# Longer early phase with uneven table-write groups, a 20-slot row ring, and the duplicate-check buffers folded into the staging rows

A Trainium2 kernel in raw Bass, reviewed for correctness before it was run.

## The reference

~~~python
import numpy as np
import jax
import jax.numpy as jnp
def _softmax(x, axis=-1):
    return jax.nn.softmax(x, axis=axis)
def _gelu(x):
    return jax.nn.gelu(x, approximate=True)
def _silu(x):
    return jax.nn.silu(x)
def _sigmoid(x):
    return jax.nn.sigmoid(x)
def _layernorm(x, axis=-1, eps=1e-05):
    m = jnp.mean(x, axis=axis, keepdims=True)
    v = jnp.var(x, axis=axis, keepdims=True)
    return (x - m) / jnp.sqrt(v + eps)
def _scatter_add(tgt, idx, src, axis=0):
    return tgt.at[idx].add(src)
def _segment_sum(src, seg, n):
    return jax.ops.segment_sum(src, seg, n)
kernel_name = 'mk_gnn_preln_d1_gnn_r64_d58f80'
def setup_inputs(seed: int=0):
    np.random.seed(seed)
    _w = jnp.asarray
    def _rec_inputs():
        import jax
        import jax.numpy as jnp
        _gk = jax.random.key(seed)
        x = -0.000202 + 1 * jax.random.normal(jax.random.fold_in(_gk, 1), (100000, 256), jnp.float32)
        src = jax.random.randint(jax.random.fold_in(_gk, 2), (25000,), 0, 100000, jnp.int32)
        dst = jax.random.randint(jax.random.fold_in(_gk, 3), (25000,), 0, 100000, jnp.int32)
        _o = jnp.argsort(dst, stable=True)
        src = src[_o]
        dst = dst[_o]
        edge_attr_64 = -5.3897e-05 + 0.999841 * jax.random.normal(jax.random.fold_in(_gk, 12), (25000, 64), jnp.float32)
        edge_weight1 = jax.random.uniform(jax.random.fold_in(_gk, 13), (25000, 1), jnp.float32, 0.0, 0.999998)
        return (x, src, dst, edge_attr_64, edge_weight1)
    x, src, dst, edge_attr_64, edge_weight1 = _rec_inputs()
    def _L0_gnn_setup():
        import jax, jax.numpy as jnp
        import numpy as np
        LOG2 = float(np.log(2.0))
        def ssp(x):
            return jax.nn.softplus(x) - LOG2
        N_ATOMS, N_EDGES, N_HF, N_RBF = (25000, 6250, 256, 64)
        key = jax.random.key(seed)
        ks = jax.random.split(key, 16)
        s = 1.0 / np.sqrt(N_HF)
        sr = 1.0 / np.sqrt(N_RBF)
        return {'x': jax.random.normal(ks[0], (N_ATOMS, N_HF), jnp.float32), 'rbf': jax.random.normal(ks[1], (N_EDGES, N_RBF), jnp.float32), 'dist_cut': jax.random.uniform(ks[2], (N_EDGES, 1), jnp.float32), 'idx_i': jax.random.randint(ks[3], (N_EDGES,), 0, N_ATOMS), 'idx_j': jax.random.randint(ks[4], (N_EDGES,), 0, N_ATOMS), 'W_in2f': jax.random.normal(ks[5], (N_HF, N_HF), jnp.float32) * s, 'Wf1': jax.random.normal(ks[6], (N_RBF, N_HF), jnp.float32) * sr, 'bf1': jnp.zeros((N_HF,), jnp.float32), 'Wf2': jax.random.normal(ks[7], (N_HF, N_HF), jnp.float32) * s, 'bf2': jnp.zeros((N_HF,), jnp.float32), 'Wo1': jax.random.normal(ks[8], (N_HF, N_HF), jnp.float32) * s, 'bo1': jnp.zeros((N_HF,), jnp.float32), 'Wo2': jax.random.normal(ks[9], (N_HF, N_HF), jnp.float32) * s, 'bo2': jnp.zeros((N_HF,), jnp.float32)}
    _L0_gnn_all = _L0_gnn_setup()
    _L0_gnn_in = {k: v for k, v in _L0_gnn_all.items() if k in ('W_in2f', 'Wf1', 'bf1', 'Wf2', 'bf2', 'Wo1', 'bo1', 'Wo2', 'bo2')}
    del _L0_gnn_all
    return {'x': x, 'src': src, 'dst': dst, 'edge_attr_64': edge_attr_64, 'edge_weight1': edge_weight1, 'L0_gnn_W_in2f': _L0_gnn_in['W_in2f'], 'L0_gnn_Wf1': _L0_gnn_in['Wf1'], 'L0_gnn_bf1': _L0_gnn_in['bf1'], 'L0_gnn_Wf2': _L0_gnn_in['Wf2'], 'L0_gnn_bf2': _L0_gnn_in['bf2'], 'L0_gnn_Wo1': _L0_gnn_in['Wo1'], 'L0_gnn_bo1': _L0_gnn_in['bo1'], 'L0_gnn_Wo2': _L0_gnn_in['Wo2'], 'L0_gnn_bo2': _L0_gnn_in['bo2']}
def reference(x, src, dst, edge_attr_64, edge_weight1, L0_gnn_W_in2f, L0_gnn_Wf1, L0_gnn_bf1, L0_gnn_Wf2, L0_gnn_bf2, L0_gnn_Wo1, L0_gnn_bo1, L0_gnn_Wo2, L0_gnn_bo2):
    import jax
    import jax.numpy as jnp
    def _L0_gnn_ref(x, rbf, dist_cut, idx_i, idx_j, W_in2f, Wf1, bf1, Wf2, bf2, Wo1, bo1, Wo2, bo2):
        import jax, jax.numpy as jnp
        import numpy as np
        LOG2 = float(np.log(2.0))
        def ssp(x):
            return jax.nn.softplus(x) - LOG2
        N_ATOMS, N_EDGES, N_HF, N_RBF = (25000, 6250, 256, 64)
        n_atoms = x.shape[0]
        h = x @ W_in2f
        Wij = ssp(rbf @ Wf1 + bf1) @ Wf2 + bf2
        Wij = Wij * dist_cut
        x_ij = h[idx_j] * Wij
        m = jax.ops.segment_sum(x_ij, idx_i, num_segments=n_atoms)
        m = ssp(m @ Wo1 + bo1) @ Wo2 + bo2
        return x + m
    h = jnp.maximum(_layernorm(x, axis=-1), 0.0)
    x = x + _L0_gnn_ref(h, edge_attr_64, edge_weight1, src, dst, L0_gnn_W_in2f, L0_gnn_Wf1, L0_gnn_bf1, L0_gnn_Wf2, L0_gnn_bf2, L0_gnn_Wo1, L0_gnn_bo1, L0_gnn_Wo2, L0_gnn_bo2)
    return x
_drawn_inputs = setup_inputs
def setup_inputs(seed=0):
    import zlib
    import numpy as np
    out = dict(_drawn_inputs(seed))
    spreads = {'L0_gnn_bf1': (0.0, 0.8),
     'L0_gnn_bf2': (0.0, 0.8),
     'L0_gnn_bo1': (0.0, 0.268),
     'L0_gnn_bo2': (0.0, 0.1)}
    factors = {'edge_weight1': 3.077}
    for name, (base, spread) in spreads.items():
        noise = np.random.default_rng([zlib.crc32(name.encode()), seed]).standard_normal(out[name].shape)
        drawn = base * np.exp(spread * noise) if base else spread * noise
        out[name] = jnp.asarray(drawn.astype(out[name].dtype))
    for name, factor in factors.items():
        out[name] = (out[name] * factor).astype(out[name].dtype)
    return out
~~~

## The kernel before

This version passed the check below.

Parts that the change does not touch are left out, as marked.

~~~python
import math
from contextlib import ExitStack
import concourse.bass as bass
from concourse import mybir
P = 128
ATOMS, EDGES, F, R = 100000, 25000, 256, 64
KC = F // P
JT = 4
QE = JT * P
QUADS = -(-EDGES // QE)
TILES = QUADS * JT
PAD_EDGES = QUADS * QE
GA = 8
GR = GA * P
GROUPS = -(-ATOMS // GR)
OVERLAP = GROUPS * GR - ATOMS
RING = 16
WRITE_QUADS = 3
EARLY = QUADS // WRITE_QUADS
TABLE_TRASH = -(-(ATOMS + 1) // P) * P
TABLE_ROWS = TABLE_TRASH + QE
SUM_TRASH = PAD_EDGES
ZERO_A = 16
ZERO_QUADS = 14
SUM_ROWS = ZERO_QUADS * ZERO_A * P
OUT_TRASH = TABLE_TRASH
OUT_ROWS = OUT_TRASH + 2 * QE
LOG2 = math.log(2.0)
EPS = 1e-5
EXP_CAP = 2.0 ** 60
assert GROUPS == 2 * QUADS and SUM_ROWS >= SUM_TRASH + QE and ZERO_QUADS <= EARLY
assert QUADS == WRITE_QUADS * EARLY + 1 and EARLY % 2 == 0 and QUADS % 2 == 1
def build(nc, x, src_cols, src_rows, dst_cols, attr_t, weight_cols, w_in, wf1, bf1, wf2, bf2, wo1, bo1, wo2, bo2, out):
    f32, i32 = mybir.dt.float32, mybir.dt.int32
    ALU, ACT = mybir.AluOpType, mybir.ActivationFunctionType
    ctx = ExitStack()
    with ctx:
        def sb(name, shape, dt=f32):
            return ctx.enter_context(nc.sbuf_tensor(name, shape, dt))
        def ps(name):
            return ctx.enter_context(nc.psum_tensor(name, [P, KC, QE], f32))
        def sem(name):
            return ctx.enter_context(nc.semaphore(name))
        def sems(name, n):
            return [sem(f"{name}{i}") for i in range(n)]
        table = nc.dram_tensor("rep_table", (TABLE_ROWS, 1), i32, kind="Internal").ap()
        sums = nc.dram_tensor("segment_sums", (SUM_ROWS, F), f32, kind="Internal").ap()
        xs = sb("xs", [P, 4, GA, F])
        hs = sb("hs", [P, 2, GA, F])
        ring = sb("ring", [P, RING, JT, F])
        row_now = sb("row_now", [P, 3, JT, F])
        xg = sb("xg", [P, 2, JT, F])
        h_rows = sb("h_rows", [P, JT, F])
        attr = sb("attr", [R, 2, QE])
        src_row = sb("src_row", [P, 2, QE], i32)
        h_t = sb("h_t", [P, KC, QE])
        soft = sb("soft", [P, KC, QE])
        msg = sb("msg", [P, KC, QE])
        y_rows = sb("y_rows", [P, JT, F])
        same = sb("same", [P, JT, QE])
        pre_row = sb("pre_row", [P, 3, QE], i32)
        hits = sb("hits", [P, 2, JT * (JT + 1) // 2 * P], mybir.dt.bfloat16)
        w_in_s = sb("w_in_s", [P, KC, F])
        wf1_s = sb("wf1_s", [R, F])
        wf2_s = sb("wf2_s", [P, KC, F])
        wo1_s = sb("wo1_s", [P, KC, F])
        wo2_s = sb("wo2_s", [P, KC, F])
        bf1_c = sb("bf1_c", [P, KC])
# ... lines 69 to 74 left out
        lone_row = sb("lone_row", [P, F])
        bo2_row = y_rows[:, 2]
        lone_hi, lone_mid = hits[:, 0, 0:F], hits[:, 0, F:2 * F]
        lone_rest, lone_low = msg[:, 0, 0:F], msg[:, 0, F:2 * F]
        lone_sum = msg[:, 1, 0:F]
        ident = sb("ident", [P, P])
        earlier = sb("earlier", [P, JT, P])
        bf16 = mybir.dt.bfloat16
        all_ones = sb("all_ones", [P, P], bf16)
        lone_parts = sb("lone_parts", [P, 2, F], bf16)
        ones = y_rows[:, 3, 0:P]
        zeros = sb("zeros", [P, F])
        neg_log2 = sb("neg_log2", [P, 1])
        eps_col = sb("eps_col", [P, 1])
        src_i = sb("src_i", [P, TILES], i32)
        dst_i = sb("dst_i", [P, TILES], i32)
        src_f = sb("src_f", [P, TILES])
        weight = sb("weight", [P, TILES])
        edge_i = sb("edge_i", [P, TILES], i32)
        trash_i = sb("trash_i", [P, JT * 2], i32)
        table_idx = sb("table_idx", [P, TILES], i32)
        spare_table = sb("spare_table", [P, TILES], i32)
        spare_less_src = sb("spare_less_src", [P, TILES])
        spare_sum = sb("spare_sum", [P, TILES], i32)
# ... lines 99 to 108 left out
        NS = 2 * GA + JT
# ... lines 110 to 198 left out
        def _(sp):
            def load(n, dst, source):
                sp.dma_start(dst, source).then_inc(weights_in[n], 16)
            def row_of(q):
                return src_rows[bass.ds(q, 1), :].partition_broadcast(P)
            def load_pre(n, k):
                sp.dma_start(pre_row[:, k], row_of(n)).then_inc(pre_loaded[k], 16)
            def by_chunk(w):
                return w.rearrange("(k p) f -> p k f", p=P)
# ... lines 208 to 216 left out
            for g in range(2):
                sp.dma_start(xs[:, g], group_rows(x, group_base(g))).then_inc(x_loaded[g], 16)
            load(8, bf1_c[:, :], bf1)
            load(3, wf1_s[:, :], wf1)
            for q in range(2):
                sp.dma_start(attr[:, q], attr_t[:, bass.ts(q, QE)]).then_inc(attr_loaded[q], 16)
                sp.dma_start(src_row[:, q], row_of(q)).then_inc(row_loaded[q], 16)
            load(2, weight[:, :], weight_cols)
            load(4, w_in_s[:, :, :], by_chunk(w_in))
            load(6, wo1_s[:, :, :], by_chunk(wo1))
            for g in range(2, 4):
                sp.dma_start(xs[:, g], group_rows(x, group_base(g))).then_inc(x_loaded[g], 16)
            sp.wait_ge(zero_made, 1)
            def body(q, s, zero=False, pre=0):
                static = isinstance(q, int)
                if zero:
                    sp.dma_start(sums[bass.ds(q * (ZERO_A * P), ZERO_A * P), :].rearrange("(p a) f -> p a f", a=ZERO_A),
                                 zeros[:, :].unsqueeze(1).broadcast_to([P, ZERO_A, F])).then_inc(sums_zeroed, 16)
                for h in range(2):
                    sp.wait_ge(half_summed, q * 4 + 2 * h + 2)
                    if static and q == 0 and h == 1:
                        sp.wait_ge(out_stored[0], 16)
                    sp.dma_start(group_rows(out, group_base(q * 2 + h)), hs[:, h]).then_inc(out_stored[h], 16)
                    if not static or q < QUADS - 2:
                        sp.dma_start(xs[:, 2 * s + h], group_rows(x, group_base(q * 2 + h + 4))
                                     ).then_inc(x_loaded[2 * s + h], 16)
                    if h == 0:
                        if not static or q < QUADS - 2:
                            sp.wait_ge(filt1_done, q + 1)
                            sp.dma_start(attr[:, s], attr_t[:, bass.ds((q + 2) * QE, QE)]).then_inc(attr_loaded[s], 16)
                        if not static or 0 < q < QUADS - 1:
                            sp.wait_ge(same_ready, q)
                            sp.dma_start(src_row[:, 1 - s], row_of(q + 1)).then_inc(row_loaded[1 - s], 16)
                        for k in range(pre):
                            sp.wait_ge(pre_used, (q + 1) * WRITE_QUADS + k + 1)
                            load_pre((q + 2) * WRITE_QUADS + k, k)
            for k in range(WRITE_QUADS):
                sp.wait_ge(pre_used, k + 1)
                load_pre(WRITE_QUADS + k, k)
            body(0, 0, True, WRITE_QUADS)
            body(1, 1, True, WRITE_QUADS)
            sp.dma_start(out[ATOMS:OUT_ROWS, :].rearrange("(p a) f -> p a f", a=(OUT_ROWS - ATOMS) // 112),
                         zeros[0:112, :].unsqueeze(1).broadcast_to([112, (OUT_ROWS - ATOMS) // 112, F])
                         ).then_inc(trash_zeroed, 16)
            with sp.Fori(1, ZERO_QUADS // 2) as r:
                body(r * 2, 0, True, WRITE_QUADS)
                body(r * 2 + 1, 1, True, WRITE_QUADS)
            body(14, 0, False, 1)
            body(15, 1)
            with sp.Fori(EARLY // 2, 23) as r:
                body(r * 2, 0)
                body(r * 2 + 1, 1)
            body(46, 0)
            body(47, 1)
            body(48, 0)
            sp.wait_ge(added, 16 * TILES)
            def load_sums(q, s, wait=True):
                if wait:
                    sp.wait_ge(f_transposed, q - 1)
                sp.dma_start(ring[:, s], sums[bass.ds(q * QE, QE), :].rearrange("(p j) f -> p j f", j=JT)
                             ).then_inc(sum_loaded[s], 16)
            load_sums(0, 0, False)
            load_sums(1, 1, False)
            with sp.Fori(1, QUADS // 2) as r:
                load_sums(r * 2, 0)
                load_sums(r * 2 + 1, 1)
            load_sums(QUADS - 1, 0)
        @block.gpsimd
        def _(pool):
            pool.memset(all_ones[:, :], 1.0).then_inc(ident_step, 1)
            pool.memset(ident[:, :], 0.0).then_inc(ident_step, 1)
            pool.memset(earlier[:, :, :], 1.0).then_inc(ident_step, 1)
            pool.iota(edge_i[:, :], [[QE, QUADS], [1, JT]], base=0, channel_multiplier=JT).then_inc(iota_made, 1)
            pool.iota(trash_i[:, :], [[P, 2 * JT]], base=OUT_TRASH, channel_multiplier=1).then_inc(iota_made, 1)
            pool.iota(spare_table[:, :], [[0, QUADS], [P, JT]], base=TABLE_TRASH, channel_multiplier=1).then_inc(iota_made, 1)
            pool.iota(spare_sum[:, :], [[-QE, QUADS], [P - 1, JT]], base=SUM_TRASH, channel_multiplier=1 - JT
                      ).then_inc(iota_made, 1)
            pool.wait_ge(ident_step, 3)
            pool.affine_select(out=ident[:, :], in_=ident[:, :], compare_op=ALU.not_equal, fill=1.0, base=0,
                               pattern=[[-1, P]], channel_multiplier=1).then_inc(const_made, 1)
# ... lines 297 to 301 left out
            def wait_alone(sem, value):
                pool.wait_ge(sem, value)
                pool.sem_inc(pool_waits, 1)
            def gather(idx, s, j):
                pool.indirect_dma_start(xg[:, s, j], None, x[:, :], at(idx)).then_inc(gathered[s], 16)
            def write_table(n, s, k):
                if not (isinstance(n, int) and n == 0):
                    wait_alone(table_written, n * (16 * JT))
                for j in range(JT):
                    c = k * JT + j
                    pool.indirect_dma_start(table[:, :], at(idx_now[:, s, c:c + 1]), val_now[:, s, c:c + 1], None
                                            ).then_inc(table_written, 16)
            def look(idx, k):
                for j in range(JT):
# ... lines 316 to 320 left out
            def add_rows(n, k, times):
                if not (isinstance(n, int) and n == 0):
                    wait_alone(added, n * (16 * JT))
                wait_alone(looked[k], times * (16 * JT))
                wait_alone(rows_staged, n + 1)
                for j in range(JT):
                    pool.indirect_dma_start(sums[:, :], at(rep_now[:, k, j:j + 1]), row_now[:, k, j], None,
                                            compute_op=ALU.add).then_inc(added, 16)
            def gather_pair(q, s, b):
                if b == 0:
                    wait_alone(edges_normed, q + 1)
                for j in (2 * b, 2 * b + 1):
                    gather(dst_now[:, s, j:j + 1], s, j)
            pool.wait_ge(weights_in[1], 16)
            for q in range(2):
                for j in range(JT):
                    gather(dst_i[:, q * JT + j:q * JT + j + 1], q, j)
            def early(q, s):
                wait_alone(staged, q + 1)
                write_table(q * 3, s, 0)
                gather_pair(q, s, 0)
                write_table(q * 3 + 1, s, 1)
                gather_pair(q, s, 1)
                write_table(q * 3 + 2, s, 2)
            early(0, 0)
            early(1, 1)
            with pool.Fori(1, EARLY // 2) as r:
                early(r * 2, 0)
                early(r * 2 + 1, 1)
            pool.wait_ge(staged, EARLY + 1)
            write_table(QUADS - 1, 0, 0)
            gather_pair(EARLY, 0, 0)
            gather_pair(EARLY, 0, 1)
            pool.wait_ge(table_written, 16 * TILES)
            for k in range(3):
                look(table_idx[:, k * JT:(k + 1) * JT], k)
            pool.wait_ge(sums_zeroed, 16 * ZERO_QUADS)
            add_rows(0, 0, 1)
            def unit(n, k, times, more=True):
                add_rows(n, k, times)
                if more:
                    look_again(n + 2, (k + 2) % 3)
            def fetch(q, s):
                wait_alone(staged, q + 1)
                gather_pair(q, s, 0)
                gather_pair(q, s, 1)
            fetch(17, 1)
            unit(1, 1, 1)
            unit(2, 2, 1)
            with pool.Fori(9, 22) as r:
                fetch(r * 2, 0)
                unit(r * 3 - 24, 0, r - 7)
                fetch(r * 2 + 1, 1)
                unit(r * 3 - 23, 1, r - 7)
                unit(r * 3 - 22, 2, r - 7)
            for q in (44, 45, 46):
                fetch(q, q % 2)
                unit(q - 2, (q - 2) % 3, (q - 2) // 3 + 1)
            for n in range(45, QUADS):
                unit(n, n % 3, n // 3 + 1, n < QUADS - 2)
            pool.wait_ge(out_idx_made, 1)
            for h in range(2):
                pool.wait_ge(out_stored[h], 16 * QUADS)
            pool.wait_ge(trash_zeroed, 16)
            def add_out(q, s, wait=True):
                wait_alone(f_rows, q + 1)
                if wait:
                    wait_alone(out_added[s], (q - s) * 32)
                for j in range(JT):
                    pool.indirect_dma_start(out[:, :], at(dst_now[:, s, j:j + 1]), ring[:, 4 + s, j], None,
                                            compute_op=ALU.add).then_inc(out_added[s], 16)
            add_out(0, 0, False)
            add_out(1, 1, False)
            with pool.Fori(1, QUADS // 2) as r:
                add_out(r * 2, 0)
                add_out(r * 2 + 1, 1)
            add_out(QUADS - 1, 0)
            pool.wait_ge(out_added[0], 64 * (QUADS // 2 + 1))
            pool.wait_ge(out_added[1], 64 * (QUADS // 2))
        @block.scalar
        def _(act):
# ... lines 402 to 411 left out
            seed(1)
            def stage_rows(n, k):
                act.wait_ge(rows_ready, n + 1)
                if not (isinstance(n, int) and n < 3):
                    act.wait_ge(added, (n - 2) * (16 * JT))
                act.activation(row_now[:, k], ring[:, bass.ds(n % RING, 1)].squeeze(1), ACT.Copy
                               ).then_inc(rows_staged, 1)
            def keep_rows(q, slot):
                act.wait_ge(merged, q + 1)
                dst = ring[:, bass.ds(slot, 1)].rearrange("p o j f -> p (o j f)")
                for k in range(KC):
                    ins = act.activation(dst[:, bass.ts(k, QE)], ps_f[:, k], ACT.Copy)
                ins.then_inc(rows_ready, 1)
            def copy_y(q):
                act.wait_ge(y_done, q + 1)
                if not (isinstance(q, int) and q == 0):
# ... lines 428 to 431 left out
                ins.then_inc(y_ready, 1)
            def copy_proj(q):
                act.wait_ge(proj_done, q + 1)
                if not (isinstance(q, int) and q == 0):
# ... lines 436 to 438 left out
                ins.then_inc(proj_ready, 1)
            def body(q, s, slot=None, stage=(), last=False):
                static = isinstance(q, int)
                def norm_stream(half):
# ... lines 443 to 474 left out
                act.activation(flat(soft[:, :, :]), flat(soft[:, :, :]), ACT.Ln, bias=1.0).then_inc(log_done, 1)
                if not (static and q == 0):
                    copy_y(q - 1)
                act.wait_ge(transposed, q + 1)
                if not (static and q == 0):
                    act.wait_ge(proj_done, q)
                for k in range(KC):
                    ins = act.activation(h_t[:, k], ps_h[:, k], ACT.Copy)
                ins.then_inc(h_t_ready, 1)
                if not last:
                    seed(q + 2)
                norm_stream(3)
            body(0, 0)
            body(1, 1)
            with act.Fori(1, EARLY // 2) as r:
                body(r * 2, 0, r * 2 - 2)
                body(r * 2 + 1, 1, r * 2 - 1)
            body(16, 0, 14, ((0, 0),))
            body(17, 1, 15, ((1, 1), (2, 2)))
            with act.Fori(9, 22) as r:
                body(r * 2, 0, (r * 2 - 2) % RING, ((r * 3 - 24, 0),))
                body(r * 2 + 1, 1, (r * 2 - 1) % RING, ((r * 3 - 23, 1), (r * 3 - 22, 2)))
            for q in range(44, QUADS):
                body(q, q % 2, (q - 2) % RING, ((q - 2, (q - 2) % 3),), last=(q == QUADS - 1))
            keep_rows(QUADS - 2, (QUADS - 2) % RING)
            stage_rows(QUADS - 2, (QUADS - 2) % 3)
            copy_proj(QUADS - 1)
            copy_y(QUADS - 1)
            keep_rows(QUADS - 1, (QUADS - 1) % RING)
            stage_rows(QUADS - 1, (QUADS - 1) % 3)
            def f_first(q, s, wait=True):
                act.wait_ge(f_transposed, q + 1)
                if wait:
                    act.wait_ge(f_soft, q - 1)
                for k in range(KC):
                    ins = act.activation(flat(ring[:, 2 + s])[:, bass.ts(k, QE)], (ps_f, ps_h)[s][:, k], ACT.Exp,
                                         bias=bo1_c[:, k:k + 1])
                ins.then_inc(f_exp, 1)
            def f_second(q, s):
                act.wait_ge(f_capped, q + 1)
                act.activation(flat(ring[:, 2 + s]), flat(ring[:, 2 + s]), ACT.Ln, bias=1.0).then_inc(f_log, 1)
            f_first(0, 0, False)
            f_first(1, 1, False)
            f_second(0, 0)
            f_second(1, 1)
            with act.Fori(1, QUADS // 2) as r:
                f_first(r * 2, 0)
                f_second(r * 2, 0)
# ... lines 523 to 527 left out
        def _(pe):
# ... lines 529 to 546 left out
            def copy_x(q, s, b, before):
                h, a0 = b // 2, (b % 2) * 4
                if b % 2 == 0:
                    pe.wait_ge(x_loaded[2 * s + h], q * 8 + (16 if s == 0 else 8))
                if not (isinstance(q, int) and q * 4 + before <= 0):
                    pe.wait_ge(half_summed, q * 4 + before)
# ... lines 553 to 557 left out
            def body(q, s, copies=((), (), ()), front=True, back=True):
# ... lines 559 to 576 left out
                if front:
                    pe.wait_ge(attr_loaded[s], q * 8 + (16 if s == 0 else 8))
                    for c in range(KC):
                        ins = pe.matmul(ps_a[:, c], wf1_s[:, bass.ts(c, P)], attr[:, s], start=True, stop=True)
# ... lines 581 to 595 left out
                if front:
                    pe.wait_ge(edges_normed, q + 1)
                    for k in range(KC):
                        for j in range(JT):
                            ins = pe.transpose(ps_h[:, k, bass.ts(j, P)], h_rows[:, j, bass.ts(k, P)], ident[:, :])
                    ins.then_inc(transposed, 1)
                if back:
                    pe.wait_ge(same_ready, q)
                    rows = ps_f[:, :, :].rearrange("p k (a f) -> p (k a) f", f=F)
                    for i in range(JT):
                        for j in range(i, JT):
                            ins = pe.matmul(rows[:, i], same[:, j, bass.ts(i, P)], y_rows[:, j],
                                            start=(j == i), stop=(j == JT - 1))
                    ins.then_inc(merged, 1)
            early = ((0, -1),), ((1, 1),), ((2, 2),)
            body(0, 0, early, back=False)
            body(1, 1, early)
            with pe.Fori(1, EARLY // 2) as r:
                body(r * 2, 0, early)
                body(r * 2 + 1, 1, early)
            with pe.Fori(EARLY // 2, QUADS // 2) as r:
                body(r * 2, 0, ((), (), ((2, -1),)))
                body(r * 2 + 1, 1, ((), ((1, -1),), ((2, 2),)))
            body(QUADS - 1, 0, ((), (), ((2, -1),)))
            body(QUADS, 1, front=False)
            def f_turn(q, s, wait=True):
                pe.wait_ge(sum_loaded[s], q * 8 + (16 if s == 0 else 8))
                if wait:
                    pe.wait_ge(f_soft, q - 1)
# ... lines 625 to 627 left out
                ins.then_inc(f_transposed, 1)
            def f_mul(q, s, wait=True):
                pe.wait_ge(f_soft, q + 1)
                if wait:
# ... lines 632 to 656 left out
        def _(dve):
# ... lines 658 to 668 left out
            dve.wait_ge(weights_in[1], 16)
            def cover_quad(n, k, wait, loads):
                dve.wait_ge(pre_loaded[k], loads * 16)
                if wait:
                    dve.wait_ge(pre_used, n if k == 0 else n - 1)
                at = 0
                for j in range(JT):
                    w = (j + 1) * P
                    ins = dve.scalar_tensor_tensor(out=hits[:, k % 2, at:at + w], in0=pre_row[:, k, 0:w],
                                                   scalar=src_f[:, bass.ds(n * JT + j, 1)],
                                                   in1=earlier[:, JT - 1 - j:JT].rearrange("p a i -> p (a i)"),
                                                   op0=ALU.is_equal, op1=ALU.mult,
                                                   accum_out=cover[:, k * JT + j:k * JT + j + 1])
                    at += w
                ins.then_inc(pre_used, 1)
            def plan(q, s, n, count=WRITE_QUADS):
                w = count * JT
                cols = bass.ds(n * JT, w)
                dve.wait_ge(pre_used, n + count)
                dve.scalar_tensor_tensor(out=idx_add[:, 0:w], in0=cover[:, 0:w], scalar=1.0, in1=spare_less_src[:, cols],
                                         op0=ALU.min, op1=ALU.mult).then_inc(index_step, 1)
                dve.scalar_tensor_tensor(out=val_add[:, 0:w], in0=cover[:, 0:w], scalar=1.0, in1=spare_sum[:, cols],
                                         op0=ALU.min, op1=ALU.mult).then_inc(index_step, 1)
                if not (isinstance(q, int) and q < 2):
                    dve.wait_ge(table_written, (q - 1) * (16 * JT * WRITE_QUADS))
                dve.wait_ge(index_step, q * 3 + 1)
                dve.tensor_tensor(idx_now[:, s, 0:w], idx_add[:, 0:w], src_f[:, cols], ALU.add).then_inc(index_step, 1)
                dve.wait_ge(index_step, q * 3 + 2)
                dve.tensor_tensor(val_now[:, s, 0:w], val_add[:, 0:w], edge_i[:, cols], ALU.add)
                dve.wait_ge(index_step, q * 3 + 3)
                dve.tensor_copy(table_idx[:, cols], idx_now[:, s, 0:w]).then_inc(staged, 1)
            def stage_dst(q, s):
                return dve.tensor_copy(dst_now[:, s], dst_i[:, bass.ds((q + 2) * JT, JT)])
            for k in range(WRITE_QUADS):
                cover_quad(k, k, k > 1, 1)
            stage_dst(0, 0)
            plan(0, 0, 0)
            dve.wait_ge(setup_act, 1)
            dve.tensor_scalar(sp0[:, :], sp0[:, :], EXP_CAP, None, ALU.min).then_inc(setup_dve, 1)
            dve.wait_ge(setup_act, 2)
            dve.tensor_tensor(sp0[:, :], sp0[:, :], bo1_c[:, :], ALU.max).then_inc(setup_dve, 1)
            dve.wait_ge(setup_dve, 3)
            dve.tensor_scalar(sp0_shift[:, :], sp0[:, :], -LOG2, None, ALU.add).then_inc(setup_dve, 1)
            dve.wait_ge(setup_dve, 4)
            for v, s0 in enumerate((sp0, sp0_shift)):
                for k in range(KC):
                    ins = dve.tensor_scalar(y_rows[:, k, v * P:(v + 1) * P], ones[:, :], s0[:, k:k + 1], None, ALU.mult)
                ins.then_inc(setup_dve, 1)
            dve.wait_ge(setup_pe, 1)
            dve.wait_ge(weights_in[9], 16)
            dve.tensor_tensor(filt_bias[:, :], ps_f[:, 0, 0:KC], bf2_c[:, :], ALU.add)
            def stream_stats(q, s, h):
                dve.wait_ge(x_loaded[2 * s + h], q * 8 + (16 if s == 0 else 8))
                for a in range(GA):
                    ins = dve.bn_stats(stats[:, s, h * GA + a], xs[:, 2 * s + h, a])
                if h == 1:
                    ins.then_inc(stats_made, 1)
            def edge_stats(q, s):
                dve.wait_ge(gathered[s], q * 32 + (64 if s == 0 else 32))
                for j in range(JT):
                    dve.bn_stats(stats[:, s, 2 * GA + j], xg[:, s, j])
# ... lines 730 to 775 left out
            dve.wait_ge(setup_done, 1)
            dve.wait_ge(pre_used, WRITE_QUADS)
            dve.tensor_copy(lone_hi, lone_row[:, :]).then_inc(lone_step, 1)
            dve.wait_ge(lone_step, 1)
            dve.tensor_tensor(lone_rest, lone_row[:, :], lone_hi, ALU.subtract)
            dve.tensor_scalar(lone_sum, lone_hi, ident[:, 0:1], None, ALU.mult).then_inc(lone_step, 1)
            dve.wait_ge(lone_step, 2)
            dve.tensor_copy(lone_mid, lone_rest).then_inc(lone_step, 1)
# ... lines 784 to 793 left out
            for n in (2, 8):
                dve.wait_ge(weights_in[n], 16)
            def keep_reps(n, k, times, more=True):
                dve.wait_ge(looked[k], times * (16 * JT))
                ins = dve.tensor_copy(rep_i[:, bass.ds(n * JT, JT)], rep_now[:, k])
                if more:
                    ins = dve.tensor_copy(look_idx[:, k], table_idx[:, bass.ds((n + 3) * JT, JT)])
                ins.then_inc(rep_saved, 1)
            def match(q, s):
                dve.wait_ge(row_loaded[s], q * 8 + (16 if s == 0 else 8))
                if not (isinstance(q, int) and q == 0):
                    dve.wait_ge(merged, q)
                for j in range(JT):
                    w = (j + 1) * P
                    ins = dve.tensor_scalar(same[:, j, 0:w], src_row[:, s, 0:w],
                                            src_f[:, bass.ds(q * JT + j, 1)], weight[:, bass.ds(q * JT + j, 1)],
                                            ALU.is_equal, ALU.mult)
                ins.then_inc(same_ready, 1)
            def message(q):
                dve.wait_ge(filt2_done, q + 1)
                dve.wait_ge(proj_ready, q + 1)
                for k in range(KC):
                    ins = dve.scalar_tensor_tensor(out=msg[:, k], in0=ps_f[:, k], scalar=filt_bias[:, k:k + 1],
                                                   in1=msg[:, k], op0=ALU.add, op1=ALU.mult)
                ins.then_inc(msg_ready, 1)
            def body(q, s, halves, write=0, keep=(), last=False, fetch=True):
                static = isinstance(q, int)
                def combine(b, between=lambda: None):
                    h, a0 = b // 2, (b % 2) * 4
                    out_rows, x_rows = hs[:, h, a0:a0 + 4], xs[:, 2 * s + h, a0:a0 + 4]
                    dve.wait_ge(stream_normed, q * 4 + b + 1)
                    by_tensor, count = halves[b]
                    if by_tensor:
                        dve.wait_ge(x_copied, count)
                        dve.tensor_tensor(flat(out_rows), flat(out_rows), flat(ps_u[:, :, :]), ALU.add
                                          ).then_inc(half_summed, 1)
                        between()
                    else:
                        dve.tensor_tensor(flat(out_rows), flat(out_rows), flat(x_rows), ALU.add).then_inc(x_added, 1)
                        between()
                        dve.wait_ge(x_added, count)
                        dve.tensor_tensor(out_rows, out_rows, lone_row[:, :].unsqueeze(1).broadcast_to([P, 4, F]),
                                          ALU.add).then_inc(half_summed, 1)
# ... lines 837 to 846 left out
                dve.wait_ge(exp_done, q + 1)
                dve.tensor_scalar(flat(soft[:, :, :]), flat(soft[:, :, :]), EXP_CAP, None, ALU.min).then_inc(capped, 1)
                if not last:
                    stream_stats(q + 1, 1 - s, 1)
                    variance_terms(q + 1, 1 - s)
                dve.wait_ge(log_done, q + 1)
                for k in range(KC):
                    ins = dve.scalar_tensor_tensor(out=soft[:, k], in0=ps_a[:, k], scalar=bf1_c[:, k:k + 1],
                                                   in1=soft[:, k], op0=ALU.add, op1=ALU.max)
                    if k == KC - 1:
                        ins.then_inc(soft_ready, 1)
                    if not last:
                        (variance_square, variance)[k](q + 1)
                if not last:
                    if fetch:
                        ins = stage_dst(q + 1, 1 - s)
                    if write:
                        for k in range(write):
                            cover_quad((q + 1) * WRITE_QUADS + k, k, True, q + 2)
                        plan(q + 1, 1 - s, (q + 1) * WRITE_QUADS, write)
                    elif fetch:
                        ins.then_inc(staged, 1)
                combine(2, (lambda: None) if last else (lambda: norm_1(q + 1)))
                if not last:
                    norm_2(q + 1)
                for n, k, times in keep:
                    keep_reps(n, k, times, more=not (isinstance(n, int) and n >= QUADS - 3))
                if not last:
                    norm_3(q + 1, 1 - s)
                combine(3, (lambda: None) if last else (lambda: norm_4(q + 1, 1 - s)))
            def early_copies(q):
                return (True, q * 3 + 1), (True, q * 3 + 2), (True, q * 3 + 3), (False, q + 1)
            def even_copies(r):
                copied, added_to = (r - EARLY // 2) * 3 + EARLY * 3, (r - EARLY // 2) * 5 + EARLY
                return (False, added_to + 1), (False, added_to + 2), (True, copied + 1), (False, added_to + 3)
            def odd_copies(r):
                copied, added_to = (r - EARLY // 2) * 3 + EARLY * 3 + 1, (r - EARLY // 2) * 5 + EARLY + 3
                return (False, added_to + 1), (True, copied + 1), (True, copied + 2), (False, added_to + 2)
            body(0, 0, early_copies(0), WRITE_QUADS)
            body(1, 1, early_copies(1), WRITE_QUADS)
            with dve.Fori(1, EARLY // 2 - 1) as r:
                body(r * 2, 0, early_copies(r * 2), WRITE_QUADS)
                body(r * 2 + 1, 1, early_copies(r * 2 + 1), WRITE_QUADS)
            body(14, 0, early_copies(14), WRITE_QUADS)
            body(15, 1, early_copies(15), 1)
            body(16, 0, even_copies(8), keep=((0, 0, 1),))
            body(17, 1, odd_copies(8), keep=((1, 1, 1), (2, 2, 1)))
            with dve.Fori(9, 22) as r:
                body(r * 2, 0, even_copies(r), keep=((r * 3 - 24, 0, r - 7),))
                body(r * 2 + 1, 1, odd_copies(r), keep=((r * 3 - 23, 1, r - 7), (r * 3 - 22, 2, r - 7)))
            for q in range(44, QUADS):
                body(q, q % 2, (even_copies, odd_copies)[q % 2](q // 2), keep=((q - 2, (q - 2) % 3, (q - 2) // 3 + 1),),
                     last=(q == QUADS - 1), fetch=(q < QUADS - 3))
            match(QUADS - 1, 0)
            message(QUADS - 1)
            for n in (QUADS - 2, QUADS - 1):
                keep_reps(n, n % 3, n // 3 + 1, more=False)
            whole = TILES // 8 * 8
            def with_spares(o, i, op):
                dve.tensor_tensor(o[:, 0:whole].rearrange("p (a b) -> p a b", b=8),
                                  i[:, 0:whole].rearrange("p (a b) -> p a b", b=8),
                                  trash_i[:, :].unsqueeze(1).broadcast_to([P, TILES // 8, 8]), op)
                return dve.tensor_tensor(o[:, whole:TILES], i[:, whole:TILES], trash_i[:, 0:TILES - whole], op)
            dve.wait_ge(y_done, QUADS)
            dve.wait_ge(rep_saved, QUADS)
# ... lines 912 to 919 left out
            def f_cap(q, s):
                dve.wait_ge(f_exp, q + 1)
                e = flat(ring[:, 2 + s])
                dve.tensor_scalar(e, e, EXP_CAP, None, ALU.min).then_inc(f_capped, 1)
            def f_max(q, s, wait=True):
                dve.wait_ge(f_log, q + 1)
                if wait:
# ... lines 927 to 932 left out
                ins.then_inc(f_soft, 1)
            def f_sub(q, s, wait=True):
                dve.wait_ge(f_out, q + 1)
                if wait:
# ... lines 937 to 963 left out
def kernel(**inputs):
# ... lines 965 to 991 left out
    args = [nc.dram_tensor(k, v.shape, mb.dt.from_np(v.dtype), kind="ExternalInput").ap() for k, v in feeds.items()]
    out = nc.dram_tensor("out_rows", (OUT_ROWS, F), mb.dt.float32, kind="ExternalOutput").ap()
# ... lines 994 to 997 left out
~~~

## The change

The table-building phase is stretched from 16 to 20 quads, writing three and two index quads in alternation instead of three each time, so each early trip carries less work. The row ring grows to 20 slots to hold merged rows until staging begins, and the staged adds catch up at two per quad over the last five bodies. To pay for the ring, `pre_row` and `hits` become views of `row_now`, `same` is packed as a triangle, and `earlier` becomes bf16. Zeroing of the sums is spread over 18 smaller stores.

~~~diff
--- before.py
+++ after.py
@@ -13,24 +13,24 @@
 GA = 8
 GR = GA * P
 GROUPS = -(-ATOMS // GR)
 OVERLAP = GROUPS * GR - ATOMS
-RING = 16
+RING = 20
 WRITE_QUADS = 3
-EARLY = QUADS // WRITE_QUADS
+EARLY = 20
 TABLE_TRASH = -(-(ATOMS + 1) // P) * P
 TABLE_ROWS = TABLE_TRASH + QE
 SUM_TRASH = PAD_EDGES
-ZERO_A = 16
-ZERO_QUADS = 14
+ZERO_A = 12
+ZERO_QUADS = EARLY - 2
 SUM_ROWS = ZERO_QUADS * ZERO_A * P
 OUT_TRASH = TABLE_TRASH
 OUT_ROWS = OUT_TRASH + 2 * QE
 LOG2 = math.log(2.0)
 EPS = 1e-5
 EXP_CAP = 2.0 ** 60
 assert GROUPS == 2 * QUADS and SUM_ROWS >= SUM_TRASH + QE and ZERO_QUADS <= EARLY
-assert QUADS == WRITE_QUADS * EARLY + 1 and EARLY % 2 == 0 and QUADS % 2 == 1
+assert QUADS == 5 * (EARLY // 2 - 1) + 4 and EARLY <= RING and QUADS % 2 == 1
 def build(nc, x, src_cols, src_rows, dst_cols, attr_t, weight_cols, w_in, wf1, bf1, wf2, bf2, wo1, bo1, wo2, bo2, out):
     f32, i32 = mybir.dt.float32, mybir.dt.int32
     ALU, ACT = mybir.AluOpType, mybir.ActivationFunctionType
     ctx = ExitStack()
@@ -48,19 +48,23 @@
         xs = sb("xs", [P, 4, GA, F])
         hs = sb("hs", [P, 2, GA, F])
         ring = sb("ring", [P, RING, JT, F])
         row_now = sb("row_now", [P, 3, JT, F])
+        row_flat = row_now[:, :, :, :].rearrange("p k j f -> p (k j f)")
+        MATCHES = JT * (JT + 1) // 2 * P
+        pre_row = row_flat[:, 0:WRITE_QUADS * QE].bitcast(i32).rearrange("p (k e) -> p k e", k=WRITE_QUADS)
+        hits = row_flat[:, WRITE_QUADS * QE:WRITE_QUADS * QE + MATCHES].bitcast(mybir.dt.bfloat16).rearrange(
+            "p (k e) -> p k e", k=2)
         xg = sb("xg", [P, 2, JT, F])
         h_rows = sb("h_rows", [P, JT, F])
         attr = sb("attr", [R, 2, QE])
         src_row = sb("src_row", [P, 2, QE], i32)
         h_t = sb("h_t", [P, KC, QE])
         soft = sb("soft", [P, KC, QE])
         msg = sb("msg", [P, KC, QE])
         y_rows = sb("y_rows", [P, JT, F])
-        same = sb("same", [P, JT, QE])
-        pre_row = sb("pre_row", [P, 3, QE], i32)
-        hits = sb("hits", [P, 2, JT * (JT + 1) // 2 * P], mybir.dt.bfloat16)
+        same = sb("same", [P, MATCHES])
+        same_at = [j * (j + 1) // 2 * P for j in range(JT)]
         w_in_s = sb("w_in_s", [P, KC, F])
         wf1_s = sb("wf1_s", [R, F])
         wf2_s = sb("wf2_s", [P, KC, F])
         wo1_s = sb("wo1_s", [P, KC, F])
@@ -77,9 +81,9 @@
         lone_hi, lone_mid = hits[:, 0, 0:F], hits[:, 0, F:2 * F]
         lone_rest, lone_low = msg[:, 0, 0:F], msg[:, 0, F:2 * F]
         lone_sum = msg[:, 1, 0:F]
         ident = sb("ident", [P, P])
-        earlier = sb("earlier", [P, JT, P])
+        earlier = sb("earlier", [P, JT, P], mybir.dt.bfloat16)
         bf16 = mybir.dt.bfloat16
         all_ones = sb("all_ones", [P, P], bf16)
         lone_parts = sb("lone_parts", [P, 2, F], bf16)
         ones = y_rows[:, 3, 0:P]
@@ -226,9 +230,9 @@
             load(6, wo1_s[:, :, :], by_chunk(wo1))
             for g in range(2, 4):
                 sp.dma_start(xs[:, g], group_rows(x, group_base(g))).then_inc(x_loaded[g], 16)
             sp.wait_ge(zero_made, 1)
-            def body(q, s, zero=False, pre=0):
+            def body(q, s, zero=False, pre=()):
                 static = isinstance(q, int)
                 if zero:
                     sp.dma_start(sums[bass.ds(q * (ZERO_A * P), ZERO_A * P), :].rearrange("(p a) f -> p a f", a=ZERO_A),
                                  zeros[:, :].unsqueeze(1).broadcast_to([P, ZERO_A, F])).then_inc(sums_zeroed, 16)
@@ -246,25 +250,29 @@
                             sp.dma_start(attr[:, s], attr_t[:, bass.ds((q + 2) * QE, QE)]).then_inc(attr_loaded[s], 16)
                         if not static or 0 < q < QUADS - 1:
                             sp.wait_ge(same_ready, q)
                             sp.dma_start(src_row[:, 1 - s], row_of(q + 1)).then_inc(row_loaded[1 - s], 16)
-                        for k in range(pre):
-                            sp.wait_ge(pre_used, (q + 1) * WRITE_QUADS + k + 1)
-                            load_pre((q + 2) * WRITE_QUADS + k, k)
-            for k in range(WRITE_QUADS):
+                        for k, (n, used) in enumerate(pre):
+                            sp.wait_ge(pre_used, used)
+                            load_pre(n, k)
+            for k in range(2):
                 sp.wait_ge(pre_used, k + 1)
                 load_pre(WRITE_QUADS + k, k)
-            body(0, 0, True, WRITE_QUADS)
-            body(1, 1, True, WRITE_QUADS)
+            def pre_even(r):
+                return (r * 5 + 5, r * 5 + 4), (r * 5 + 6, r * 5 + 5), (r * 5 + 7, r * 5 + 3)
+            def pre_odd(r):
+                return (r * 5 + 8, r * 5 + 6), (r * 5 + 9, r * 5 + 7)
+            body(0, 0, True, pre_even(0))
+            body(1, 1, True, pre_odd(0))
             sp.dma_start(out[ATOMS:OUT_ROWS, :].rearrange("(p a) f -> p a f", a=(OUT_ROWS - ATOMS) // 112),
                          zeros[0:112, :].unsqueeze(1).broadcast_to([112, (OUT_ROWS - ATOMS) // 112, F])
                          ).then_inc(trash_zeroed, 16)
-            with sp.Fori(1, ZERO_QUADS // 2) as r:
-                body(r * 2, 0, True, WRITE_QUADS)
-                body(r * 2 + 1, 1, True, WRITE_QUADS)
-            body(14, 0, False, 1)
-            body(15, 1)
-            with sp.Fori(EARLY // 2, 23) as r:
+            with sp.Fori(1, EARLY // 2 - 2) as r:
+                body(r * 2, 0, True, pre_even(r))
+                body(r * 2 + 1, 1, True, pre_odd(r))
+            body(16, 0, True, pre_even(8)[:2])
+            body(17, 1, True, ((47, 46), (48, 47)))
+            with sp.Fori(EARLY // 2 - 1, 23) as r:
                 body(r * 2, 0)
                 body(r * 2 + 1, 1)
             body(46, 0)
             body(47, 1)
@@ -334,22 +342,24 @@
             pool.wait_ge(weights_in[1], 16)
             for q in range(2):
                 for j in range(JT):
                     gather(dst_i[:, q * JT + j:q * JT + j + 1], q, j)
-            def early(q, s):
+            def early(q, s, n, count=WRITE_QUADS):
                 wait_alone(staged, q + 1)
-                write_table(q * 3, s, 0)
+                write_table(n, s, 0)
                 gather_pair(q, s, 0)
-                write_table(q * 3 + 1, s, 1)
+                write_table(n + 1, s, 1)
                 gather_pair(q, s, 1)
-                write_table(q * 3 + 2, s, 2)
-            early(0, 0)
-            early(1, 1)
-            with pool.Fori(1, EARLY // 2) as r:
-                early(r * 2, 0)
-                early(r * 2 + 1, 1)
+                if count == 3:
+                    write_table(n + 2, s, 2)
+            early(0, 0, 0)
+            early(1, 1, 3, 2)
+            with pool.Fori(1, EARLY // 2 - 1) as r:
+                early(r * 2, 0, r * 5)
+                early(r * 2 + 1, 1, r * 5 + 3, 2)
+            early(18, 0, 45, 2)
+            early(19, 1, 47, 2)
             pool.wait_ge(staged, EARLY + 1)
-            write_table(QUADS - 1, 0, 0)
             gather_pair(EARLY, 0, 0)
             gather_pair(EARLY, 0, 1)
             pool.wait_ge(table_written, 16 * TILES)
             for k in range(3):
@@ -363,21 +373,21 @@
             def fetch(q, s):
                 wait_alone(staged, q + 1)
                 gather_pair(q, s, 0)
                 gather_pair(q, s, 1)
-            fetch(17, 1)
+            fetch(21, 1)
             unit(1, 1, 1)
             unit(2, 2, 1)
-            with pool.Fori(9, 22) as r:
+            with pool.Fori(EARLY // 2 + 1, 22) as r:
                 fetch(r * 2, 0)
-                unit(r * 3 - 24, 0, r - 7)
+                unit(r * 3 - 30, 0, r - 9)
                 fetch(r * 2 + 1, 1)
-                unit(r * 3 - 23, 1, r - 7)
-                unit(r * 3 - 22, 2, r - 7)
-            for q in (44, 45, 46):
-                fetch(q, q % 2)
-                unit(q - 2, (q - 2) % 3, (q - 2) // 3 + 1)
-            for n in range(45, QUADS):
+                unit(r * 3 - 29, 1, r - 9)
+                unit(r * 3 - 28, 2, r - 9)
+            for n in range(36, QUADS):
+                if n in (36, 38, 40):
+                    q = 44 + (n - 36) // 2
+                    fetch(q, q % 2)
                 unit(n, n % 3, n // 3 + 1, n < QUADS - 2)
             pool.wait_ge(out_idx_made, 1)
             for h in range(2):
                 pool.wait_ge(out_stored[h], 16 * QUADS)
@@ -488,21 +498,23 @@
             body(1, 1)
             with act.Fori(1, EARLY // 2) as r:
                 body(r * 2, 0, r * 2 - 2)
                 body(r * 2 + 1, 1, r * 2 - 1)
-            body(16, 0, 14, ((0, 0),))
-            body(17, 1, 15, ((1, 1), (2, 2)))
-            with act.Fori(9, 22) as r:
-                body(r * 2, 0, (r * 2 - 2) % RING, ((r * 3 - 24, 0),))
-                body(r * 2 + 1, 1, (r * 2 - 1) % RING, ((r * 3 - 23, 1), (r * 3 - 22, 2)))
+            body(20, 0, 18, ((0, 0),))
+            body(21, 1, 19, ((1, 1), (2, 2)))
+            with act.Fori(EARLY // 2 + 1, 22) as r:
+                body(r * 2, 0, (r * 2 - 2) % RING, ((r * 3 - 30, 0),))
+                body(r * 2 + 1, 1, (r * 2 - 1) % RING, ((r * 3 - 29, 1), (r * 3 - 28, 2)))
             for q in range(44, QUADS):
-                body(q, q % 2, (q - 2) % RING, ((q - 2, (q - 2) % 3),), last=(q == QUADS - 1))
-            keep_rows(QUADS - 2, (QUADS - 2) % RING)
-            stage_rows(QUADS - 2, (QUADS - 2) % 3)
-            copy_proj(QUADS - 1)
-            copy_y(QUADS - 1)
-            keep_rows(QUADS - 1, (QUADS - 1) % RING)
-            stage_rows(QUADS - 1, (QUADS - 1) % 3)
+                n = (q - 44) * 2 + 36
+                body(q, q % 2, (q - 2) % RING, ((n, n % 3), (n + 1, (n + 1) % 3)), last=(q == QUADS - 1))
+            keep_rows(47, 47 % RING)
+            copy_proj(48)
+            stage_rows(46, 46 % 3)
+            copy_y(48)
+            stage_rows(47, 47 % 3)
+            keep_rows(48, 48 % RING)
+            stage_rows(48, 48 % 3)
             def f_first(q, s, wait=True):
                 act.wait_ge(f_transposed, q + 1)
                 if wait:
                     act.wait_ge(f_soft, q - 1)
@@ -603,9 +615,9 @@
                     pe.wait_ge(same_ready, q)
                     rows = ps_f[:, :, :].rearrange("p k (a f) -> p (k a) f", f=F)
                     for i in range(JT):
                         for j in range(i, JT):
-                            ins = pe.matmul(rows[:, i], same[:, j, bass.ts(i, P)], y_rows[:, j],
+                            ins = pe.matmul(rows[:, i], same[:, same_at[j] + i * P:same_at[j] + (i + 1) * P], y_rows[:, j],
                                             start=(j == i), stop=(j == JT - 1))
                     ins.then_inc(merged, 1)
             early = ((0, -1),), ((1, 1),), ((2, 2),)
             body(0, 0, early, back=False)
@@ -680,18 +692,18 @@
                                                    op0=ALU.is_equal, op1=ALU.mult,
                                                    accum_out=cover[:, k * JT + j:k * JT + j + 1])
                     at += w
                 ins.then_inc(pre_used, 1)
-            def plan(q, s, n, count=WRITE_QUADS):
+            def plan(q, s, n, count, written):
                 w = count * JT
                 cols = bass.ds(n * JT, w)
                 dve.wait_ge(pre_used, n + count)
                 dve.scalar_tensor_tensor(out=idx_add[:, 0:w], in0=cover[:, 0:w], scalar=1.0, in1=spare_less_src[:, cols],
                                          op0=ALU.min, op1=ALU.mult).then_inc(index_step, 1)
                 dve.scalar_tensor_tensor(out=val_add[:, 0:w], in0=cover[:, 0:w], scalar=1.0, in1=spare_sum[:, cols],
                                          op0=ALU.min, op1=ALU.mult).then_inc(index_step, 1)
                 if not (isinstance(q, int) and q < 2):
-                    dve.wait_ge(table_written, (q - 1) * (16 * JT * WRITE_QUADS))
+                    dve.wait_ge(table_written, written * (16 * JT))
                 dve.wait_ge(index_step, q * 3 + 1)
                 dve.tensor_tensor(idx_now[:, s, 0:w], idx_add[:, 0:w], src_f[:, cols], ALU.add).then_inc(index_step, 1)
                 dve.wait_ge(index_step, q * 3 + 2)
                 dve.tensor_tensor(val_now[:, s, 0:w], val_add[:, 0:w], edge_i[:, cols], ALU.add)
@@ -701,9 +713,9 @@
                 return dve.tensor_copy(dst_now[:, s], dst_i[:, bass.ds((q + 2) * JT, JT)])
             for k in range(WRITE_QUADS):
                 cover_quad(k, k, k > 1, 1)
             stage_dst(0, 0)
-            plan(0, 0, 0)
+            plan(0, 0, 0, WRITE_QUADS, 0)
             dve.wait_ge(setup_act, 1)
             dve.tensor_scalar(sp0[:, :], sp0[:, :], EXP_CAP, None, ALU.min).then_inc(setup_dve, 1)
             dve.wait_ge(setup_act, 2)
             dve.tensor_tensor(sp0[:, :], sp0[:, :], bo1_c[:, :], ALU.max).then_inc(setup_dve, 1)
@@ -804,9 +816,9 @@
                 if not (isinstance(q, int) and q == 0):
                     dve.wait_ge(merged, q)
                 for j in range(JT):
                     w = (j + 1) * P
-                    ins = dve.tensor_scalar(same[:, j, 0:w], src_row[:, s, 0:w],
+                    ins = dve.tensor_scalar(same[:, same_at[j]:same_at[j] + w], src_row[:, s, 0:w],
                                             src_f[:, bass.ds(q * JT + j, 1)], weight[:, bass.ds(q * JT + j, 1)],
                                             ALU.is_equal, ALU.mult)
                 ins.then_inc(same_ready, 1)
             def message(q):
@@ -815,9 +827,9 @@
                 for k in range(KC):
                     ins = dve.scalar_tensor_tensor(out=msg[:, k], in0=ps_f[:, k], scalar=filt_bias[:, k:k + 1],
                                                    in1=msg[:, k], op0=ALU.add, op1=ALU.mult)
                 ins.then_inc(msg_ready, 1)
-            def body(q, s, halves, write=0, keep=(), last=False, fetch=True):
+            def body(q, s, halves, write=(), keep=(), last=False, fetch=True):
                 static = isinstance(q, int)
                 def combine(b, between=lambda: None):
                     h, a0 = b // 2, (b % 2) * 4
                     out_rows, x_rows = hs[:, h, a0:a0 + 4], xs[:, 2 * s + h, a0:a0 + 4]
@@ -860,11 +872,12 @@
                 if not last:
                     if fetch:
                         ins = stage_dst(q + 1, 1 - s)
                     if write:
-                        for k in range(write):
-                            cover_quad((q + 1) * WRITE_QUADS + k, k, True, q + 2)
-                        plan(q + 1, 1 - s, (q + 1) * WRITE_QUADS, write)
+                        n, count, loads, written = write
+                        for k in range(count):
+                            cover_quad(n + k, k, True, loads if k == 2 else q + 2)
+                        plan(q + 1, 1 - s, n, count, written)
                     elif fetch:
                         ins.then_inc(staged, 1)
                 combine(2, (lambda: None) if last else (lambda: norm_1(q + 1)))
                 if not last:
@@ -881,26 +894,33 @@
                 return (False, added_to + 1), (False, added_to + 2), (True, copied + 1), (False, added_to + 3)
             def odd_copies(r):
                 copied, added_to = (r - EARLY // 2) * 3 + EARLY * 3 + 1, (r - EARLY // 2) * 5 + EARLY + 3
                 return (False, added_to + 1), (True, copied + 1), (True, copied + 2), (False, added_to + 2)
-            body(0, 0, early_copies(0), WRITE_QUADS)
-            body(1, 1, early_copies(1), WRITE_QUADS)
-            with dve.Fori(1, EARLY // 2 - 1) as r:
-                body(r * 2, 0, early_copies(r * 2), WRITE_QUADS)
-                body(r * 2 + 1, 1, early_copies(r * 2 + 1), WRITE_QUADS)
-            body(14, 0, early_copies(14), WRITE_QUADS)
-            body(15, 1, early_copies(15), 1)
-            body(16, 0, even_copies(8), keep=((0, 0, 1),))
-            body(17, 1, odd_copies(8), keep=((1, 1, 1), (2, 2, 1)))
-            with dve.Fori(9, 22) as r:
-                body(r * 2, 0, even_copies(r), keep=((r * 3 - 24, 0, r - 7),))
-                body(r * 2 + 1, 1, odd_copies(r), keep=((r * 3 - 23, 1, r - 7), (r * 3 - 22, 2, r - 7)))
+            def write_odd(r):
+                return r * 5 + 3, 2, None, r * 5
+            def write_even(r):
+                return r * 5 + 5, 3, r + 2, r * 5 + 3
+            body(0, 0, early_copies(0), write_odd(0))
+            body(1, 1, early_copies(1), write_even(0))
+            with dve.Fori(1, EARLY // 2 - 2) as r:
+                body(r * 2, 0, early_copies(r * 2), write_odd(r))
+                body(r * 2 + 1, 1, early_copies(r * 2 + 1), write_even(r))
+            body(16, 0, early_copies(16), write_odd(8))
+            body(17, 1, early_copies(17), (45, 2, None, 43))
+            body(18, 0, early_copies(18), (47, 2, None, 45))
+            body(19, 1, early_copies(19))
+            body(20, 0, even_copies(10), keep=((0, 0, 1),))
+            body(21, 1, odd_copies(10), keep=((1, 1, 1), (2, 2, 1)))
+            with dve.Fori(EARLY // 2 + 1, 22) as r:
+                body(r * 2, 0, even_copies(r), keep=((r * 3 - 30, 0, r - 9),))
+                body(r * 2 + 1, 1, odd_copies(r), keep=((r * 3 - 29, 1, r - 9), (r * 3 - 28, 2, r - 9)))
             for q in range(44, QUADS):
-                body(q, q % 2, (even_copies, odd_copies)[q % 2](q // 2), keep=((q - 2, (q - 2) % 3, (q - 2) // 3 + 1),),
-                     last=(q == QUADS - 1), fetch=(q < QUADS - 3))
+                n = (q - 44) * 2 + 36
+                body(q, q % 2, (even_copies, odd_copies)[q % 2](q // 2),
+                     keep=[(m, m % 3, m // 3 + 1) for m in (n, n + 1)], last=(q == QUADS - 1), fetch=(q < QUADS - 3))
             match(QUADS - 1, 0)
             message(QUADS - 1)
-            for n in (QUADS - 2, QUADS - 1):
+            for n in range(46, QUADS):
                 keep_reps(n, n % 3, n // 3 + 1, more=False)
             whole = TILES // 8 * 8
             def with_spares(o, i, op):
                 dve.tensor_tensor(o[:, 0:whole].rearrange("p (a b) -> p a b", b=8),
~~~

## The check

The check is the build for the chip, then a run in the instruction-level simulator with its race detector on. The run must end, and the outputs must be finite and agree with the reference within bounds. The ways it can end:

A. it passes
B. a data race: two accesses to the same memory (SBUF, PSUM or DRAM) that nothing orders, a PSUM bank conflict among them
C. a semaphore race: a wait that different increments can meet, or an increment or clear that is not ordered with a wait and can change what the wait sees
D. deadlock or hang: instructions wait on each other for ever, whether the build finds the cycle, the simulator stops, or the run times out
E. NaN or inf turns up in an output or on the way
F. wrong values: finite, but they differ from the reference by more than the check allows
G. a read of memory that was never written or still holds another tile's data, or an access out of bounds
H. the build refuses the kernel: no space, an operand or instruction that the hardware rules do not allow, or a check of the builder such as low-precision accumulation
I. the chip stops the program with an error

## The review, before the run

**Aliased staging memory (highest risk).** `row_now` has 3072 words per partition. `pre_row` takes words 0–1535 and `hits` takes 1536–2815, so both fit.
- The last cover reads are quads 47 and 48, in DVE `body(18)`. The first `row_now` write is `stage_rows(0, 0)`, in Act `body(20)`.
- In the old tail, body q staged row q-2 under `act.wait_ge(rows_ready, n + 1)`, so `keep_rows` must precede staging inside the body.
- Here that is `keep_rows(18)`, which waits for `merged` 19. PE needs `same_ready` 19 for that, from `match(18)` in DVE `body(19)`, after every cover. The SP loads come earlier still. Closed.

**`pre_row` reloads.** Slots 0 and 1 get quads 3,4, then 5,6, 8,9, 10,11 and so on. Slot 2 gets 2, 7, 12, …, 42.
- Each wait names the cover that frees the slot: `(r * 5 + 7, r * 5 + 3)` frees quad 5r+2, and `(r * 5 + 8, r * 5 + 6)` frees 5r+5.
- DVE load counts match: `q + 2` for slots 0 and 1 (20th load in SP `body(17)`, used in DVE `body(18)`), and `r + 2` for slot 2.
- `hits[:, k % 2]` reuse stays covered by the `n` or `n-1` wait after a group of two as well as three.

**Table writes.** The groups are 0–2, 3–4, 5–7, …, 40–42, 43–44, 45–46, 47–48: 49 quads on both Pool and DVE.
- `written` is always the end of the group that last used that `idx_now` slot: 3 for q=2, 5 for q=3, 43 for q=18, 45 for q=19.
- `index_step` still grows by three per plan over q=0..19. `staged` for q=20 comes from the `elif fetch` in `body(19)`.

**Zeroing.** 18 × 12 × 128 = 27648 rows, against 25600 needed. SP bodies 0–17 all zero, and Pool waits for 16 × 18.

**Ring.** `keep_rows(20)` overwrites slot 0 in Act `body(22)`, after row 0 was staged in `body(20)`. In trip r, rows through 3r-31 are staged before slot 2r-22 is reused, which holds from r=11. The F phase reuses slots 0–7 only after `added` reaches 16 × TILES, which implies all 49 stagings.

**Deadlock in the tail.** Act stages 36,37 through 44,45 in bodies 44–48, then 46, 47, 48.
- Staging 45 needs add 42, whose rows were staged in Act `body(47)` and whose lookup needs `keep_reps(39)` from DVE `body(45)`.
- DVE `body(48)` keeps 44 and 45, needing Pool units 42 and 43, whose rows come from Act `body(47)`.
- Unit 46 needs stage 46, which sits before `copy_y(48)`. Stage 47 follows `copy_y(48)`, and `copy_proj(48)` precedes both, so `message(48)` can run. No cycle.
- `fetch(44..46)` runs before units 36, 38 and 40, early enough for the statistics of quads 46–48. `looked` and `rep_saved` totals still reach their waits.

**Copies.** At q=20, `x_copied` is 60 and `x_added` is 20, equal to the bases in `even_copies(10)`.

**Layout and numerics.** `same_at` is 0, 128, 384, 768, ending at 1280; writer and matmul agree for i ≤ j. `earlier` holds only zeros and ones, exact in bf16, and `accum_out` still goes to the unchanged `cover`.

**Least trust: build limits.** The net SBUF change is +16384 − 3072 − 6144 − 5120 − 1024 = +1024 bytes per partition. Visible buffers plus an estimate for the hidden small ones come to about 209 KB, against about 212,992 bytes usable (the Trainium skill, "SBUF — State Buffer": 224 KiB less the 16 KiB descriptor scratch). That fits, but not by much. `n % RING` in Act's loop is now a runtime modulo by 20 instead of 16, and `bitcast` views appear on SBUF; both depend on the builder.

A 0.79, B 0.05, C 0.01, D 0.03, E 0.01, F 0.03, G 0.01, H 0.06, I 0.01

Forecast: A

## The result

The version passed the check.

## Which parts matter

Each of these was run through the same check:

- the change without its part at lines 17 to 32 (from `RING = 16`) of the kernel before: was refused by the build ("IndexError: For AP AP { tensor: Py(0x7f4a2a652340), offset: Int(0), ap: BoxedI64Pairs([[256, 28672], [1, 256]]), const_val: None, runtime_checks: RuntimeChecks(None), dep_tracking_offset: None }, index DynSlice(start=32768, size=2048, step=1), with start_max=32768, for dimension 0 is out of range [0, 28672). This range may be overly conservative - you can refine it with nc.s_assert_within/ge/le() /   line 1014, in kernel: build(nc, *args, out) /   line 202, in build: @block.sync")
- the change without its part at lines 230 to 351 (from `def body(q, s, zero=False, pre=0):`) of the kernel before: was refused by the build ("IndexError: For AP AP { tensor: Py(0x7f6919051800), offset: Int(0), ap: BoxedI64Pairs([[512, 49], [1, 512]]), const_val: None, runtime_checks: RuntimeChecks(None), dep_tracking_offset: None }, index DynSlice(start=RuntimeValue(val=BinaryOp(left=RuntimeValue(val=BinaryOp(left=RuntimeValue(val=BinaryOp(left=RuntimeValue(val=RegisterHandles(handles=(RegisterHandle(name="SP_SP___fori_116_i_snap_119", engine=SP),)), min_val=1, max_val=8, guaranteed_mod_val=0, out_of_modulus=1), right=RuntimeValue(val=2, min_val=2, max_val=2, guaranteed_mod_val=0, out_of_modul")

## Why

Both runs with a part left out were refused at build by an index bound, so they show only that parts of the change must move together.
- **Without the constants.** `ZERO_QUADS * ZERO_A * P` stays 14 × 16 × 128 = 28672 rows. The new `body(16, 0, True, ...)` asks for rows from 16 × 16 × 128 = 32768, the printed start.
- **Without the part at lines 230 to 351.** The SP loop runs r up to 8 (the printed `max_val=8`). The old `load_pre((q + 2) * WRITE_QUADS + k, k)` then asks for quad 54 already at q = 16, and `src_rows` has 49 rows.

The rest is read from the code, which passed as a whole.

**Shared bytes of `row_now`.** `pre_row` covers words 0–1535 and `hits` 1536–2815, so together they reach into all three staging slots.
- `stage_rows` has no wait on `added` for n < 3, so the ordering is indirect.
- DVE covers quads 47 and 48 in `body(18)`, and `plan` then waits `dve.wait_ge(pre_used, n + count)`, which is 49.
- Later come `match(18)`, PE's `merged` and Act's `keep_rows(18)`, and only then staging in Act `body(20)`. The place of `match` and `keep_rows` inside the bodies is inferred, since those lines are left out.
- Staging two bodies earlier could have written over bytes that covers still use (not run).

**Reloads of `pre_row`.** `(r * 5 + 5, r * 5 + 4)` waits until quad 5r+3 has left slot 0. One less would let the DMA race with that cover (not run). The wait `r * 5 + 3` for slot 2 is already implied by the two before it.

**Load counts.** Slots 0 and 1 are filled once per body, but slot 2 only every second body, hence `loads if k == 2 else q + 2`.
- With q + 2 for all slots, DVE `body(1)` would wait for a third load of slot 2.
- SP issues that load in its `body(2)`, after waiting for `half_summed` 10, which DVE gives only in its own later `body(2)`. That is a deadlock (not run).

**`written`.** The values end the group that last used the `idx_now` slot: 5r for plan 2r+1, 5r+3 for plan 2r+2. The old formula `(q - 1) * (16 * JT * WRITE_QUADS)` would make plan 8 wait for 21 quads when only 20 had been planned, which is a hang (not run).

**Ring.** Act `body(2r)` keeps row 2r−2 over row 2r−22. Rows through 3r−31 are staged by then: at r = 11, row 2 against a need for row 0. Sixteen slots with the longer early phase would give `body(18)` slot 16, past the end of the ring; taken modulo 16 it would overwrite row 0, before staging in `body(20)`. `assert EARLY <= RING` refuses that pairing.

**Tail.** Bodies 44–48 stage 36 to 45, two each. Staging 45 waits for add 42, whose rows Act staged in `body(47)`. `copy_proj(48)` comes before `stage_rows(46, 46 % 3)`, so `message(48)` does not wait behind stagings 46 to 48.

**Space.** The SBUF change is 16384 − 6144 − 5120 − 3072 − 1024 = +1024 bytes per partition. The build accepted it, along with the runtime modulo by 20.

No run isolates the shared bytes, the ring length or the tail order, and no timing is shown.

## On a chip

The Trainium skill, "DMA: Bandwidth & Descriptors", says that on trn2 an accumulating DMA can lose another write that lands on the same bytes while it is in flight. The code waits between quads with `wait_alone(added, n * (16 * JT))`, but the four adds of a quad fly together and rely on distinct rows. Whether the simulator models that loss, and how fast the new schedule runs, is not shown.

## The review in hindsight

The forecast was right. The deciding step was tracing the indirect order behind the shared bytes: "PE needs `same_ready` 19 for that, from `match(18)` in DVE `body(19)`, after every cover." It did not rest on an `added` wait, which `stage_rows` lacks for n < 3. It also recovered the hidden position of `keep_rows` from the old tail: that version passed, and staging ahead of `keep_rows` in the same body would have left Act waiting on itself.

The group ends, load counts, ring inequality and tail order were checked with numbers, and those numbers hold on a second count. The review could have noted that the slot-2 reload wait is weaker than the two before it, so it carries no weight; this does not affect the verdict.

It put least trust in the build limits. The build took the SBUF layout, the `bitcast` views and the modulo by 20. The two refusals in the part-left-out runs were index bounds, for which the whole change has the right numbers.

## What to carry to other kernels

When a schedule is regrouped, recount every table extent, loop bound and index formula together: both runs with one part left out were refused for an index past the end of a DRAM tensor. When groups become uneven, replace products such as `(q - 1) * WRITE_QUADS` by the end of the group that last used the buffer, and count loads per slot. When two buffers come to share bytes, find the last access of the old use and follow the waits from there to the first write of the new one, even where no semaphore joins the two directly.
